# A change to a kernel

A Trainium2 kernel in raw Bass. Each change is traced through the code before it is run; then its result is given, and at the end why.

## The inputs

The reference program's inputs, by name, type and shape:

~~~text
x: float32 [1250, 512]
src: int32 [21250]
dst: int32 [21250]
edge_weight: float32 [21250]
L0_gnn_weight: float32 [512, 512]
L0_gnn_bias: float32 [512]
L0_mix_W_in: float32 [512, 512]
L0_mix_b_in: float32 [512]
L0_mix_Wq: float32 [64, 32]
L0_mix_Wk: float32 [64, 32]
L0_mix_Wv: float32 [64, 64]
L0_mix_W_out: float32 [512, 512]
L0_mix_b_out: float32 [512]
L0_ffn_attn_w: float32 [512, 1]
L0_ffn_attn_b: float32 [1]
L0_ffn_gate_w: float32 [512, 8]
L0_ffn_gate_b: float32 [8]
L0_ffn_w1: float32 [8, 512, 256]
L0_ffn_b1: float32 [8, 256]
L0_ffn_w2: float32 [8, 256, 512]
L0_ffn_b2: float32 [8, 512]
~~~

## The kernel

This version passes the check below. Parts that the changes do not touch are left out, as marked.

~~~python
from contextlib import ExitStack
import numpy as np
import concourse.bass as bass
from concourse import mybir
ALU = mybir.AluOpType
ACT = mybir.ActivationFunctionType
AX = mybir.AxisListType
F32, F16, BF16 = mybir.dt.float32, mybir.dt.float16, mybir.dt.bfloat16
I32, U32 = mybir.dt.int32, mybir.dt.uint32
P = 128
EPS = 1e-5
FAR = -1e30
def build(nc, x, src, dst, edge_weight, gnn_w, gnn_b, w_in, b_in, wq, wk, wv, w_out, b_out,
          attn_w, attn_b, gate_w, gate_b, w1, b1, w2, b2, out):
    N, D = x.shape
    NE = src.shape[0]
    HD, SL = wq.shape
    NH = D // HD
    NX, _, H = w1.shape
    T = (N + P - 1) // P
    NP = T * P
    TAIL = N - (T - 1) * P
    C = D // P
    HC = H // P
    RB = 16
    SEG = P // RB
    SPAN = NP // SEG
    BY_SPAN = (1 << 21) // SPAN + 1
    NB = NP // RB
    WIN = 3
    WE = WIN * P
    NT = NB * WIN
    GB = 512 // SPAN
    NG = (NB + GB - 1) // GB
    EP = 125
    EC = NE // EP
    LOW = 8
    BH = NB // LOW
# ... lines 39 to 41 left out
    Q = 4
    RING = 3
    SLOTS = [2, 1, 1] * T + [3, 3, 4, 4, 3, 3]
    assert sum(SLOTS) * Q == NT
    adj = nc.dram_tensor("adjacency", (NP, NP), F32).ap()
    adj_blocks = adj.rearrange("(b r) (h l) -> b (r h) l", r=RB, h=SEG)
    ctx = ExitStack()
    with ctx:
        def sb(name, shape, dt=F32):
            return ctx.enter_context(nc.sbuf_tensor(name, shape, dt))
        def sem(name):
            return ctx.enter_context(nc.semaphore(name))
        bank = [ctx.enter_context(nc.psum_tensor(f"bank{i}", [P, 512], F32)) for i in range(8)]
        ident = sb("ident", [P, P])
        ones = sb("ones", [P, P])
        iota_i = sb("iota_i", [P, SPAN], I32)
# ... lines 58 to 68 left out
        xn = sb("xn", [P, T, D])
        support = sb("support", [P, T, D])
        w_in_sb = sb("w_in_sb", [P, C, D])
        w_vo = sb("w_vo", [P, C, D])
# ... lines 73 to 105 left out
        q_t = sb("q_t", [P, 2, NP])
        k_max_t = sb("k_max_t", [P, 2])
        k_inv = sb("k_inv", [P, 2])
        mid_t = sb("mid_t", [P, C, P])
        def carve(space, at, rows, dims, dt=F32):
            n = int(np.prod(dims))
            words = n if dt in (F32, I32) else (n + 1) // 2
            flat = space[0:rows, at:at + words]
            if dt is not F32:
                flat = flat.bitcast(dt)
            names = [f"d{i}" for i in range(len(dims))]
            view = flat[:, 0:n].rearrange(f"p ({' '.join(names)}) -> p {' '.join(names)}",
                                          **dict(zip(names[1:], dims[1:]))) if len(dims) > 1 else flat
            return view, at + words
        adj_space = sb("adj_space", [P, T * NP])
        AT = adj_space[:].rearrange("p (t n) -> p t n", t=T)
        at = 0
        w_gnn, at = carve(adj_space, at, P, [C, D])
        w_out_sb, at = carve(adj_space, at, P, [C, D])
        w_in_t, at = carve(adj_space, at, P, [C, D])
        w_qk, at = carve(adj_space, at, P, [C, D])
        hot_hi, at = carve(adj_space, at, EP, [EC, BH], BF16)
        below_lo, at = carve(adj_space, at, EP, [EC, LOW + 1], BF16)
        dst_w, at = carve(adj_space, at, NB, [WE], I32)
        src_w, at = carve(adj_space, at, NB, [WE], I32)
        t_i, at = carve(adj_space, at, NB, [4, WE], I32)
        key_w, at = carve(adj_space, at, NB, [WE])
        assert at <= T * NP
        x2_space = sb("x2_space", [P, C * NP])
        x2_t = x2_space[:].rearrange("p (c n) -> p c n", c=C)
        k_sb, at = carve(x2_space, 0, P, [T, D // 2])
        b_out_b = x2_space[:, at:at + D]
        kxn, at = carve(x2_space, at, P, [2, D])
        kxn_t, at = carve(x2_space, at, P, [C, 2, P])
        place_w, at = carve(x2_space, at, NB, [WE])
        assert at <= C * NP
        hot_space = sb("hot_space", [P, (RING * (3 * P + SPAN) + 2 * P) * Q // 2])
        hot_row, at = carve(hot_space, 0, P, [RING, 3, P, Q], BF16)
        hot_col, at = carve(hot_space, at, P, [RING, SPAN, Q], BF16)
        hot_key, at = carve(hot_space, at, P, [2, P, Q], BF16)
        wgt_r = stage[:].rearrange("p a b n -> p (a b n)")[:, 0:NT]
        junk, at = carve(hot_space, 0, P, [D])
        pool_acc, at = carve(hot_space, at, P, [D])
        pool_add, at = carve(hot_space, at, P, [2, D])
        x_t_space = sb("x_t_space", [P, 2 * C * P])
        x_t, _ = carve(x_t_space, 0, P, [2, C, P])
        k_diag, at = carve(x_t_space, 0, P, [2, P])
        k_max, at = carve(x_t_space, at, P, [D // 2])
        z_sb, _ = carve(x_t_space, 0, P, [2, D])
        s = {}
        def S(name):
            if name not in s:
                s[name] = sem(name)
            return s[name]
        XT, SUP, QK, QT = [[(k, t) for t in range(T)] for k in ("x_t", "support", "qk", "q_t")]
        uses = [
            ["count", "edges"] + [("adj", g) for g in range(0, NG, 2)]
            + [("expert", i) for i in range(0, 2 * T, 4)],
            ["start", "weights"] + ["covered"] + [("adj", g) for g in range(1, NG, 2)]
            + [("expert", i) for i in range(1, 2 * T, 4)],
            ["two_vt", ("w_in_t", 0), ("w_in_t", 2), "b_qk_row"] + XT + ["k_max_t"]
            + [("x2_t", m) for m in range(0, T, 2)] + ["score_max"] + [("expert", i) for i in range(2, 2 * T, 4)],
            [("w_in_t", 1), ("w_in_t", 3), "b_qk"] + QT + ["k_max_b"]
            + [("x2_t", m) for m in range(1, T, 2)] + ["score_b"] + [("expert", i) for i in range(3, 2 * T, 4)],
            [("w_vo", 0), ("w_qk", 0)] + SUP[0::2] + [("kxn", 0), "mid_t"] + [("out", m) for m in range(0, T, 4)]
            + ["pooled"] + [("hid", i) for i in range(0, 12, 4)],
            [("w_vo", 1), ("w_qk", 1)] + SUP[1::2] + [("kxn", 1), ("z", 0)] + [("out", m) for m in range(1, T, 4)]
            + ["gates"] + [("hid", i) for i in range(1, 12, 4)],
            [("w_vo", 2), ("w_qk", 2)] + QK[0::2] + ["k_sum", ("kxn_t", 0), ("z", 1)]
            + [("out", m) for m in range(2, T, 4)] + ["gates_b"] + [("hid", i) for i in range(2, 12, 4)],
            [("w_vo", 3), ("w_qk", 3)] + QK[1::2] + [("kxn_t", 1)] + [("out", m) for m in range(3, T, 4)]
            + [("hid", i) for i in range(3, 12, 4)],
        ]
        turn = {use: (b, n) for b, keys in enumerate(uses) for n, use in enumerate(keys)}
        filled = [sem(f"filled{b}") for b in range(8)]
        drained = [sem(f"drained{b}") for b in range(8)]
        def pt(use):
            return bank[turn[use][0]]
        def wait_free(eng, use):
            b, n = turn[use]
            if n:
                eng.wait_ge(drained[b], n)
        def wait_filled(eng, use):
            b, n = turn[use]
            eng.wait_ge(filled[b], n + 1)
        def wait_drained(eng, use):
            b, n = turn[use]
            eng.wait_ge(drained[b], n + 1)
        def groups_ended(before, after):
            ends = [min((g + 1) * GB, NB) * WIN for g in range(NG)]
            return [g for g in range(NG) if before < ends[g] <= after]
        def slot_tiles(k):
            return Q * sum(SLOTS[:k]), Q * sum(SLOTS[:k + 1])
# ... lines 199 to 202 left out
        tiny = sb("tiny", [P, 64])
        gw_sb = sb("gw_sb", [P, C, NX])
        gb_row = sb("gb_row", [1, NX])
        pooled = sb("pooled", [P, C])
        gate_b2 = sb("gate_b2", [P, 2])
        neg = sb("neg", [P, 2 * T + 1])
        fade = sb("fade", [P, T, 2])
        pool_sum = sb("pool_sum", [P, 1])
        pool_share = sb("pool_share", [P, 1])
        hid = AT[:, 0:4, :]
        e_w1 = AT[:, 4:6, 0:C * H].rearrange("p e (c h) -> p e c h", c=C)
        e_w2 = AT[:, 6:8, 0:HC * D].rearrange("p e (c n) -> p e c n", c=HC)
        e_b2 = AT[:, 8, 0:2 * D].rearrange("p (e n) -> p e n", e=2)
        e_b1 = tiny[:, 32:32 + 2 * HC].rearrange("p (e c) -> p e c", e=2)
        pre = support[:, 0:4, :]
        post = support[:, 4:8, :]
        rep_iota = stage[:, 0, 0, 0:P]
        rep_row = stage[:, 0, 1, 0:P]
        rep_col = stage[:, 0, 2, :]
        rep_acc = stage[:, 1, 0, :]
        rep_key, at = carve(hot_space, 0, EP, [EC])
        rep_place, at = carve(hot_space, at, EP, [EC])
        block = ctx.enter_context(nc.Block())
        @block.sync
        def _(sp):
            as_list = lambda a: a.rearrange("(p c) -> p c", p=EP)
            sp.dma_start(dst_all[:], as_list(dst)).then_inc(S("dst_in"), 16)
            sp.wait_ge(S("x_pad"), 1)
            third = T // 3
            for i in range(3):
                sp.dma_start(x_sb[:, third * i:third * (i + 1), :],
                             x[P * third * i:P * third * (i + 1), :].rearrange("(t p) d -> p t d", p=P)
                             ).then_inc(S(f"x_in{i}"), 16)
            sp.dma_start(x_sb[0:TAIL, T - 1, :], x[P * (T - 1):N, :]).then_inc(S("x_tail"), 16)
            sp.dma_start(w_gnn[:], gnn_w.rearrange("(c p) n -> p c n", p=P)).then_inc(S("w_gnn_in"), 16)
            sp.dma_start(src_all[:], as_list(src)).then_inc(S("list_in"), 16)
            sp.dma_start(w_all[:], as_list(edge_weight)).then_inc(S("list_in"), 16)
            sp.dma_start(b_sum[:], gnn_b.partition_broadcast(P)).then_inc(S("b_sum_in"), 16)
            sp.dma_start(b_out_b, b_out.partition_broadcast(P)).then_inc(S("b_sum_in"), 16)
            sp.dma_start(aw_b[:], attn_w.rearrange("d o -> (d o)").partition_broadcast(P)).then_inc(S("gate_in"), 16)
            sp.dma_start(ab_b[:], attn_b.partition_broadcast(P)).then_inc(S("gate_in"), 16)
            sp.dma_start(gw_sb[:], gate_w.rearrange("(c p) e -> p c e", p=P)).then_inc(S("gate_in"), 16)
            sp.dma_start(gb_row[:], gate_b.rearrange("(o e) -> o e", o=1)).then_inc(S("gate_in"), 16)
            for g in range(NG):
                nb = min(GB, NB - g * GB)
                wait_drained(sp, ("adj", g))
                sp.dma_start(adj_blocks[g * GB:g * GB + nb].rearrange("b q l -> q b l"),
                             stage[:, g % 2, 0:nb, :]).then_inc(S(f"adj_out{g % 2}"), 16)
            for half in range(2):
                sp.wait_ge(S(f"adj_out{half}"), 16 * ((NG + 1 - half) // 2))
            sp.wait_ge(S("missing_known"), 1)
            missing = sp.value_load(missing_i[0:1, 0:1], min_val=-NE, max_val=NE)
            with sp.If(missing != 0):
                with sp.Fori(0, NB) as b:
                    sp.wait_ge(S("block_summed"), b + 1)
                    sp.dma_start(adj_blocks[bass.ds(b, 1)].rearrange("b q l -> q (b l)"),
                                 rep_acc[:]).then_inc(S("block_out"), 16)
                sp.wait_ge(S("block_out"), 16 * NB)
            with sp.Else():
                sp.nop()
            for k in range(T):
                sp.dma_start(AT[:, k, :], adj[P * k:P * (k + 1), :]).then_inc(S(f"adj_in{k}"), 16)
            sp.wait_ge(S("chosen"), 1)
            wait_filled(sp, ("out", T - 1))
            for e in range(2):
                ex = sp.value_load(g_idx[0:1, e:e + 1], min_val=0, max_val=NX - 1)
                sp.dma_start(e_w1[:, e], w1[bass.ds(ex, 1)].rearrange("e (c p) h -> p (e c) h", p=P)
                             ).then_inc(S(f"w1_in{e}"), 16)
                sp.dma_start(e_b1[:, e, :], b1[bass.ds(ex, 1)].rearrange("e (p c) -> p (e c)", p=P)
                             ).then_inc(S(f"b1_in{e}"), 16)
                sp.dma_start(e_w2[:, e], w2[bass.ds(ex, 1)].rearrange("e (p c) h -> p (e c) h", p=P)
                             ).then_inc(S(f"w2_in{e}"), 16)
                sp.dma_start(e_b2[:, e, :], b2[bass.ds(ex, 1)].rearrange("e n -> (e n)").partition_broadcast(P)
                             ).then_inc(S(f"b2_in{e}"), 16)
            for m in range(T):
                rows = P if m < T - 1 else TAIL
                sp.wait_ge(S("y_ready"), m + 1)
                sp.dma_start(out[P * m:P * m + rows, :], x_sb[0:rows, m, :]).then_inc(S("y_out"), 16)
            sp.wait_ge(S("y_out"), 16 * T)
        @block.gpsimd
        def _(pool):
            pool.memset(x_sb[:, T - 1, :], 0.0).then_inc(S("x_pad"), 1)
            pool.iota(iota_i[:], [[1, SPAN]], base=0, channel_multiplier=0).then_inc(S("iota_i"), 1)
            pool.iota(part_i[:], [[0, 1]], base=0, channel_multiplier=1).then_inc(S("iota_i"), 1)
            pool.memset(two_qk[:], 0.0).then_inc(S("two_zero"), 1)
            pool.memset(two_v[:], 0.0).then_inc(S("two_zero"), 1)
            pool.memset(ident[:], 0.0).then_inc(S("const0"), 1)
            pool.memset(is_high[:], 0.0).then_inc(S("const0"), 1)
            pool.memset(above_high[:], 1.0).then_inc(S("const0"), 1)
            pool.memset(tail_far[:], 0.0).then_inc(S("const0"), 1)
            pool.wait_ge(S("const0"), 4)
            pool.affine_select(out=ident[:], in_=ident[:], compare_op=ALU.not_equal, fill=1.0, base=0,
                               pattern=[[-1, P]], channel_multiplier=1).then_inc(S("ident"), 1)
            pool.affine_select(out=is_high[:], in_=is_high[:], compare_op=ALU.not_equal, fill=1.0, base=0,
                               pattern=[[1, BH], [0, LOW]], channel_multiplier=-1).then_inc(S("digits"), 1)
            pool.affine_select(out=above_high[:], in_=above_high[:], compare_op=ALU.is_gt, fill=0.0, base=0,
                               pattern=[[1, BH], [0, LOW]], channel_multiplier=-1).then_inc(S("digits"), 1)
            pool.affine_select(out=tail_far[:], in_=tail_far[:], compare_op=ALU.is_ge, fill=FAR, base=TAIL - 1,
                               pattern=[[0, 1]], channel_multiplier=-1).then_inc(S("const"), 1)
            pool.memset(ones[:], 1.0).then_inc(S("const"), 1)
            pool.memset(mid_t[:], 0.0).then_inc(S("const"), 1)
            pool.wait_ge(S("starts"), 1)
            for dst_sb, table in ((dst_w, dst), (src_w, src), (wgt_w, edge_weight)):
                pool.indirect_dma_start(out=dst_sb[:], out_offset=None, in_=table.rearrange("(e o) -> e o", o=1),
                                        in_offset=bass.IndirectOffsetOnAxis(ap=start_u[:], axis=0)
                                        ).then_inc(S("window_in"), 16)
            pool.wait_ge(S("b_sum_in"), 32)
            pool.tensor_tensor(b_sum[:], b_sum[:], b_out_b, ALU.add).then_inc(S("b_sum"), 1)
            pool.wait_ge(S("b_sum"), 1)
            pool.wait_ge(S("normed"), T)
            for t in range(T):
                pool.tensor_tensor(x_sb[:, t, :], x_sb[:, t, :], b_sum[:], ALU.add).then_inc(S("x_biased"), 1)
        @block.tensor
        def _(pe):
            mm = nc.tensor.matmul
            def end(ins, use):
                ins.then_inc(filled[turn[use][0]], 1)
# ... lines 320 to 394 left out
            def turn_q(t):
                wait_free(pe, ("q_t", t))
                pe.wait_ge(S("q_ready"), t + 1)
                for h in range(2):
                    last = nc.tensor.transpose(pt(("q_t", t))[:, P * h:P * h + P],
                                               q_buf[:, t % 4, P * h:P * h + P], ident[:])
                end(last, ("q_t", t))
# ... lines 402 to 472 left out
                        last = nc.tensor.transpose(pt(("kxn_t", i))[:, (2 * j + h) * P:(2 * j + h + 1) * P],
                                                   kxn[:, h, P * c:P * c + P], ident[:])
# ... lines 475 to 490 left out
            def turn_x2(m):
                wait_free(pe, ("x2_t", m))
                pe.wait_ge(S("normed2"), m + 1)
                for c in range(C):
                    last = nc.tensor.transpose(pt(("x2_t", m))[:, P * c:P * c + P],
                                               xn[:, m, P * c:P * c + P], ident[:])
                end(last, ("x2_t", m))
            for m in range(T + 2):
                if m < T:
                    wait_free(pe, ("out", m))
                    for k in range(T):
                        if m == 0:
                            pe.wait_ge(S(f"adj_in{k}"), 16)
                            wait_drained(pe, ("support", k))
                        mm(pt(("out", m))[:], AT[:, k, P * m:P * m + P], support[:, k, :], start=(k == 0), stop=False)
                    if m == 0:
                        wait_drained(pe, ("q_t", T - 1))
                    for h in range(2):
                        if m == 0:
# ... lines 510 to 513 left out
                if m >= 2:
                    turn_x2(m - 2)
            wait_free(pe, "score_max")
            pe.wait_ge(S("score_top"), T)
            end(nc.tensor.transpose(pt("score_max")[0:1, 0:P], neg[:, 2 * T:2 * T + 1], ident[:]), "score_max")
            wait_drained(pe, "score_max")
            wait_free(pe, "score_b")
            end(mm(pt("score_b")[:, 0:1], ones[0:1, :], tiny[0:1, 1:2], start=True, stop=True), "score_b")
            pe.wait_ge(S("pool_share"), 1)
# ... lines 523 to 526 left out
            end(mm(pt("pooled")[0:1, 8:9], pool_share[:], pool_sum[:], start=True, stop=True), "pooled")
            wait_drained(pe, "pooled")
            wait_free(pe, "gates")
            for c in range(C):
                last = mm(pt("gates")[0:1, 0:NX], pooled[:, c:c + 1], gw_sb[:, c, :], start=(c == 0), stop=(c == C - 1))
            end(last, "gates")
            pe.wait_ge(S("shares"), 1)
            wait_free(pe, "gates_b")
            end(mm(pt("gates_b")[:, 0:2], ones[0:1, :], tiny[0:1, 24:26], start=True, stop=True), "gates_b")
            for i in range(12):
                e, half, chunk = i // 6, i // 3 % 2, i % 3
                n0, n1 = 512 * chunk, min(512 * (chunk + 1), NP)
                wait_free(pe, ("hid", i))
                if i % 6 == 0:
                    pe.wait_ge(S(f"w1_in{e}"), 16)
                    for m in (T - 1, T - 2):
                        wait_drained(pe, ("x2_t", m))
                for c in range(C):
                    last = mm(pt(("hid", i))[:, 0:n1 - n0], e_w1[:, e, c, half:H:HC], x2_t[:, c, n0:n1],
                              start=(c == 0), stop=(c == C - 1))
                end(last, ("hid", i))
            for m in range(T):
                for e in range(2):
                    use = ("expert", 2 * m + e)
                    wait_free(pe, use)
                    if m == 0:
                        pe.wait_ge(S(f"w2_in{e}"), 16)
                        for i in range(6 * e, 6 * e + 6):
                            wait_drained(pe, ("hid", i))
                    for c in range(HC):
                        last = mm(pt(use)[:], hid[:, 2 * e + c, P * m:P * m + P], e_w2[:, e, c, :],
                                  start=(c == 0), stop=(c == HC - 1))
                    end(last, use)
        @block.scalar
        def _(act):
            cp = nc.scalar.copy
            def drain(use, out_ap, in_ap):
                wait_filled(act, use)
                cp(out_ap, in_ap).then_inc(drained[turn[use][0]], 1)
            def drain_x2(m):
                wait_filled(act, ("x2_t", m))
                cp(x2_t[:, :, P * m:P * m + P], pt(("x2_t", m))[:].rearrange("p (c n) -> p c n", c=C)
                   ).then_inc(drained[turn[("x2_t", m)][0]], 1)
            def pool_tile(t):
                if t == 0:
                    return
                act.wait_ge(S("score_top"), t + 1)
                nc.scalar.activation(fade[:, t, :], neg[:, 2 * t:2 * t + 2], ACT.Exp, bias=neg[:, 2 * t + 2:2 * t + 3],
                                     scale=-1.0).then_inc(S("fade"), 1)
                act.wait_ge(S("fade"), t)
                if t >= 3:
                    act.wait_ge(S("pool_added"), 2 * (t - 2))
                nc.scalar.activation(pool_add[:, t % 2, :], xn[:, t, :], ACT.Identity, scale=fade[:, t, 1:2]
                                     ).then_inc(S("pool_add"), 1)
            act.dma_start(w_in_sb[:], w_in.rearrange("(c p) n -> p c n", p=P)).then_inc(S("w_in_in"), 16)
            act.wait_ge(S("two_zero"), 2)
            for i in range(2):
                act.dma_start(two_qk[HD * i:HD * i + HD, 0, i, :], wq).then_inc(S("two_in"), 16)
                act.dma_start(two_qk[HD * i:HD * i + HD, 1, i, :], wk).then_inc(S("two_in"), 16)
                act.dma_start(two_v[HD * i:HD * i + HD, HD * i:HD * i + HD], wv).then_inc(S("two_in"), 16)
            act.dma_start(w_out_sb[:], w_out.rearrange("(c p) n -> p c n", p=P)).then_inc(S("w_out_in"), 16)
            act.dma_start(b_in_col[:], b_in.rearrange("(c p) -> p c", p=P),
                          allow_slow_non_contiguous=True).then_inc(S("b_in_in"), 16)
            drain("two_vt", two_vt[:], pt("two_vt")[:, 0:P])
            for p in range(C):
                drain(("w_in_t", p), w_in_t[:, p, :], pt(("w_in_t", p))[:])
            act.wait_ge(S("variances"), 1)
            act.wait_ge(S("eps"), 1)
            nc.scalar.activation(spread[:], moments[:, :, 1], ACT.Sqrt, bias=eps[:]).then_inc(S("spread"), 1)
            for p in range(C):
# ... lines 597 to 601 left out
            def groups(k):
                for g in groups_ended(*slot_tiles(k)):
                    nb = min(GB, NB - g * GB)
                    if g >= 2:
                        act.wait_ge(S(f"adj_out{g % 2}"), 16 * (g // 2))
                    drain(("adj", g), stage[:, g % 2, 0:nb, :].rearrange("p b l -> p (b l)"),
                          pt(("adj", g))[:, 0:nb * SPAN])
            for t in range(T + 2):
                if t < T:
                    if t >= 2:
                        wait_filled(act, ("qk", t - 2))
                    drain(("x_t", t), x_t[:, t % 2].rearrange("p c n -> p (c n)"), pt(("x_t", t))[:])
                    groups(3 * t)
# ... lines 615 to 617 left out
                if 1 <= t <= T:
                    act.wait_ge(S("q_less"), t)
                    nc.scalar.activation(q_buf[:, (t - 1) % 4, :], q_buf[:, (t - 1) % 4, :], ACT.Exp
                                         ).then_inc(S("q_exp"), 1)
                if t >= 2:
                    wait_filled(act, ("q_t", t - 2))
                    cp(q_t[:, :, P * (t - 2):P * (t - 1)],
                       pt(("q_t", t - 2))[:, 0:2 * P].rearrange("p (h n) -> p h n", h=2)
                       ).then_inc(drained[turn[("q_t", t - 2)][0]], 1)
            groups(3 * T)
            groups(3 * T + 1)
            act.wait_ge(S("k_less"), 1)
            nc.scalar.activation(k_sb[:], k_sb[:], ACT.Exp).then_inc(S("k_exp"), 1)
            for k in range(3 * T + 2, len(SLOTS)):
# ... lines 632 to 636 left out
            for m in range(T):
                act.wait_ge(S("moments2"), m + 1)
                nc.scalar.activation(spread[:, m:m + 1], moments[:, m, 1:2], ACT.Sqrt, bias=eps[:]
                                     ).then_inc(S("spread2"), 1)
# ... lines 641 to 646 left out
            pool_tile(T - 1)
            act.wait_ge(S("score_far"), 1)
            nc.scalar.activation(pool_share[:], neg[:, 2 * T:2 * T + 1], ACT.Exp, bias=tiny[:, 2:3], scale=-1.0
                                 ).then_inc(S("pool_share"), 1)
            act.wait_ge(S("gate_less"), 1)
            nc.scalar.activation(tiny[0:1, 8:8 + NX], tiny[0:1, 8:8 + NX], ACT.Exp, accum_out=tiny[0:1, 5:6]
                                 ).then_inc(S("gate_exp"), 1)
            nc.scalar.activation(tiny[0:1, 16:18], tiny[0:1, 16:18], ACT.Exp).then_inc(S("gate_exp"), 1)
            for i in range(12):
                e, half, chunk = i // 6, i // 3 % 2, i % 3
                n0, n1 = 512 * chunk, min(512 * (chunk + 1), NP)
                wait_filled(act, ("hid", i))
                if i % 6 == 0:
                    act.wait_ge(S(f"b1_in{e}"), 16)
                nc.scalar.activation(hid[:, 2 * e + half, n0:n1], pt(("hid", i))[:, 0:n1 - n0], ACT.Gelu,
                                     bias=e_b1[:, e, half:half + 1]).then_inc(drained[turn[("hid", i)][0]], 1)
            for i in range(2 * T):
                act.wait_ge(S("pre"), i + 1)
                if i >= 4:
                    act.wait_ge(S("y_ready"), (i - 4) // 2 + 1)
                nc.scalar.activation(post[:, i % 4, :], pre[:, i % 4, :], ACT.Gelu).then_inc(S("post"), 1)
        @block.vector
        def _(v):
            link_count = [0]
            def link(ins):
                link_count[0] += 1
                ins.then_inc(S("v_link"), 1)
                v.wait_ge(S("v_link"), link_count[0])
# ... lines 675 to 695 left out
            def moments_of(t):
                link(nc.vector.bn_stats(stats[:, t, :], x_sb[:, t, :]))
                return nc.vector.bn_aggr(moments[:, t, :], stats[:, t, :])
# ... lines 699 to 701 left out
            wait_filled(v, "count")
            nc.vector.tensor_copy(count_sb[:], pt("count")[0:BH, 0:LOW + 1]).then_inc(drained[0], 1)
            wait_filled(v, "start")
            link(tt(start_parts[:], pt("start")[0:NB, 0:LOW], low_mask[0:NB, :], ALU.mult))
            link(tr(start_f[:, 0:1], start_parts[:], AX.X, ALU.add))
            tt(start_f[:, 1:2], start_f[:, 0:1], pt("start")[0:NB, 16:17], ALU.add).then_inc(drained[1], 1)
            wait_drained(v, "start")
            ts(start_u[:], start_f[:, 1:2], float(NE - WE), None, ALU.min).then_inc(S("starts"), 1)
# ... lines 710 to 786 left out
            def share_q(t):
                v.wait_ge(S("q_exp"), t + 1)
                q = q_buf[:, t % 4, :].rearrange("p (h s) -> p h s", h=NH)
                link(tr(q_red[:, t, 1, :], q, AX.X, ALU.add))
                link(nc.vector.reciprocal(q_red[:, t, 2, :], q_red[:, t, 1, :]))
                tt(q, q, q_red[:, t, 2, :].unsqueeze(2).to_broadcast([P, NH, SL]), ALU.mult
                   ).then_inc(S("q_ready"), 1)
# ... lines 794 to 826 left out
            with v.If(missing != 0):
# ... lines 828 to 841 left out
                with v.Fori(0, NB) as b:
# ... lines 843 to 845 left out
                    with v.Fori(0, EC) as c:
# ... lines 847 to 850 left out
                        v.wait_ge(S("rep_done"), b * EC + c + 1)
                        tt(rep_acc, rep_acc, bank[0][:, 0:SPAN], ALU.add).then_inc(S("rep_added"), 1)
                        v.wait_ge(S("rep_added"), b * EC + c + 1)
                        v.nop()
# ... lines 855 to 859 left out
            wait_filled(v, "k_sum")
            nc.vector.reciprocal(k_inv[:], pt("k_sum")[:, 0:2]).then_inc(drained[turn["k_sum"][0]], 1)
            wait_drained(v, "k_sum")
            v.wait_ge(S("b_sum"), 1)
            for h in range(2):
                wait_filled(v, ("kxn", h))
                ts(kxn[:, h, :], pt(("kxn", h))[:], k_inv[:, h:h + 1], None, ALU.mult
                   ).then_inc(drained[turn[("kxn", h)][0]], 1)
            wait_filled(v, "mid_t")
            v.wait_ge(S("b_in_in"), 16)
            for p in range(C):
                for i in range(2):
# ... lines 872 to 875 left out
                    if (p, i) == (C - 1, 1):
                        last.then_inc(drained[turn["mid_t"][0]], 1)
                    else:
                        link(last)
            def pool_update(t):
                v.wait_ge(S("pool_add"), t)
                if t == 1:
                    before, total = xn[:, 0, :], ones[:, 0:1]
                else:
                    before, total = pool_acc, pool_sum[:]
                    v.wait_ge(S("pool_added"), 2 * (t - 1))
                nc.vector.scalar_tensor_tensor(out=pool_acc, in0=before, scalar=fade[:, t, 0:1],
                                               in1=pool_add[:, t % 2, :], op0=ALU.mult, op1=ALU.add
                                               ).then_inc(S("pool_added"), 1)
                nc.vector.scalar_tensor_tensor(out=pool_sum[:], in0=total, scalar=fade[:, t, 0:1],
                                               in1=fade[:, t, 1:2], op0=ALU.mult, op1=ALU.add
                                               ).then_inc(S("pool_added"), 1)
            v.wait_ge(S("x_biased"), T)
            v.wait_ge(S("gate_in"), 64)
            for m in range(T + 1):
                if m < T:
                    wait_filled(v, ("out", m))
                    tt(x_sb[:, m, :], x_sb[:, m, :], pt(("out", m))[:], ALU.add
                       ).then_inc(drained[turn[("out", m)][0]], 1)
                    wait_drained(v, ("out", m))
                    moments_of(m).then_inc(S("moments2"), 1)
# ... lines 902 to 915 left out
                    before = 2 * t if t else 1
                    tt(neg[:, 2 * t + 2:2 * t + 3], neg[:, before:before + 1], neg[:, 2 * t + 1:2 * t + 2], ALU.min
                       ).then_inc(S("score_top"), 1)
                    v.wait_ge(S("score_top"), t + 1)
                    if t >= 2:
                        pool_update(t - 1)
            wait_filled(v, "score_max")
            tr(tiny[0:1, 1:2], pt("score_max")[0:1, 0:P], AX.X, ALU.min).then_inc(drained[turn["score_max"][0]], 1)
            pool_update(T - 1)
            wait_filled(v, "score_b")
            nc.vector.tensor_copy(tiny[:, 2:3], pt("score_b")[:, 0:1]).then_inc(drained[turn["score_b"][0]], 1)
            wait_drained(v, "score_b")
            v.sem_inc(S("score_far"), 1)
            wait_filled(v, "pooled")
            nc.vector.tensor_copy(pooled[:], pt("pooled")[:, 0:C]).then_inc(S("pooled"), 1)
            nc.vector.reciprocal(tiny[0:1, 4:5], pt("pooled")[0:1, 8:9]).then_inc(drained[turn["pooled"][0]], 1)
            wait_drained(v, "pooled")
            wait_filled(v, "gates")
            nc.vector.scalar_tensor_tensor(out=tiny[0:1, 8:8 + NX], in0=pt("gates")[0:1, 0:NX], scalar=tiny[0:1, 4:5],
                                           in1=gb_row[:], op0=ALU.mult, op1=ALU.add
                                           ).then_inc(drained[turn["gates"][0]], 1)
            wait_drained(v, "gates")
            link(nc.vector.max(tiny[0:1, 16:24], tiny[0:1, 8:8 + NX]))
            nc.vector.max_index(g_idx[:], tiny[0:1, 16:24], tiny[0:1, 8:8 + NX]).then_inc(S("chosen"), 1)
            link(nc.vector.tensor_copy(tiny[0:1, 6:7], tiny[0:1, 16:17]))
            v.wait_ge(S("chosen"), 1)
            ts(tiny[0:1, 8:24], tiny[0:1, 8:24], tiny[0:1, 6:7], None, ALU.subtract).then_inc(S("gate_less"), 1)
            v.wait_ge(S("gate_exp"), 2)
            link(nc.vector.reciprocal(tiny[0:1, 7:8], tiny[0:1, 5:6]))
            link(ts(tiny[0:1, 16:18], tiny[0:1, 16:18], tiny[0:1, 7:8], None, ALU.mult))
            link(tt(tiny[0:1, 26:27], tiny[0:1, 16:17], tiny[0:1, 17:18], ALU.add))
            link(ts(tiny[0:1, 26:27], tiny[0:1, 26:27], 1e-9, None, ALU.add))
            link(nc.vector.reciprocal(tiny[0:1, 27:28], tiny[0:1, 26:27]))
            ts(tiny[0:1, 24:26], tiny[0:1, 16:18], tiny[0:1, 27:28], None, ALU.mult).then_inc(S("shares"), 1)
            wait_filled(v, "gates_b")
            nc.vector.tensor_copy(gate_b2[:], pt("gates_b")[:, 0:2]).then_inc(drained[turn["gates_b"][0]], 1)
            wait_drained(v, "gates_b")
            def combine(m):
                v.wait_ge(S("post"), 2 * m + 2)
                link(nc.vector.scalar_tensor_tensor(out=x_sb[:, m, :], in0=post[:, 2 * m % 4, :], scalar=gate_b2[:, 0:1],
                                                    in1=x_sb[:, m, :], op0=ALU.mult, op1=ALU.add))
                nc.vector.scalar_tensor_tensor(out=x_sb[:, m, :], in0=post[:, (2 * m + 1) % 4, :],
                                               scalar=gate_b2[:, 1:2], in1=x_sb[:, m, :], op0=ALU.mult,
                                               op1=ALU.add).then_inc(S("y_ready"), 1)
            for m in range(T):
                for e in range(2):
                    i = 2 * m + e
                    wait_filled(v, ("expert", i))
                    if m == 0:
                        v.wait_ge(S(f"b2_in{e}"), 16)
                    if i >= 4:
                        v.wait_ge(S("post"), i - 3)
                    tt(pre[:, i % 4, :], pt(("expert", i))[:], e_b2[:, e, :], ALU.add
                       ).then_inc(drained[turn[("expert", i)][0]], 1)
                    wait_drained(v, ("expert", i))
                    v.sem_inc(S("pre"), 1)
                if m >= 1:
                    combine(m - 1)
            combine(T - 1)
_INS = ["x", "src", "dst", "edge_weight", "L0_gnn_weight", "L0_gnn_bias", "L0_mix_W_in", "L0_mix_b_in", "L0_mix_Wq",
        "L0_mix_Wk", "L0_mix_Wv", "L0_mix_W_out", "L0_mix_b_out", "L0_ffn_attn_w", "L0_ffn_attn_b", "L0_ffn_gate_w",
        "L0_ffn_gate_b", "L0_ffn_w1", "L0_ffn_b1", "L0_ffn_w2", "L0_ffn_b2"]
def kernel(**inputs):
# ... lines 979 to 982 left out
    for name in _INS:
        a = np.ascontiguousarray(inputs[name])
        arrays[f"in_{name}"] = a
        args.append(nc.dram_tensor(f"in_{name}", a.shape, mybir.dt.from_np(a.dtype), kind="ExternalInput").ap())
    shape = tuple(inputs["x"].shape)
    args.append(nc.dram_tensor("out_y", shape, F32, kind="ExternalOutput").ap())
# ... lines 989 to 992 left out
~~~

## The check

Each version is built for the chip and then run in the instruction-level simulator with its race detector on. The run must end, and the outputs must be finite and agree with the reference within bounds. A version can fail by a data race, a semaphore race, a deadlock, NaN or inf, wrong values, a read of memory that it has not written, or a refusal by the build. The simulator fills memory that was never written with NaN and refuses most reads of bytes that still belong to an earlier tile.

## Change 1, to the kernel above

~~~diff
--- before.py
+++ after.py
@@ -7,6 +7,7 @@
 AX = mybir.AxisListType
 F32, F16, BF16 = mybir.dt.float32, mybir.dt.float16, mybir.dt.bfloat16
 I32, U32 = mybir.dt.int32, mybir.dt.uint32
+F32R = mybir.dt.float32r
 P = 128
 EPS = 1e-5
 FAR = -1e30
@@ -47,8 +48,13 @@
     adj_blocks = adj.rearrange("(b r) (h l) -> b (r h) l", r=RB, h=SEG)
     ctx = ExitStack()
     with ctx:
+        place = {}
         def sb(name, shape, dt=F32):
-            return ctx.enter_context(nc.sbuf_tensor(name, shape, dt))
+            tensor = ctx.enter_context(nc.sbuf_tensor(name, shape, dt))
+            place[name] = nc.sbuf_base - int(np.prod(shape[1:])) * (2 if dt in (F16, BF16) else 4)
+            return tensor
+        def over(name, shape, dt, space, at=0):
+            return nc.alloc_sbuf_tensor_at(name, shape, dt, offset=place[space] + at)
         def sem(name):
             return ctx.enter_context(nc.semaphore(name))
         bank = [ctx.enter_context(nc.psum_tensor(f"bank{i}", [P, 512], F32)) for i in range(8)]
@@ -132,7 +138,6 @@
         key_w, at = carve(adj_space, at, NB, [WE])
         assert at <= T * NP
         x2_space = sb("x2_space", [P, C * NP])
-        x2_t = x2_space[:].rearrange("p (c n) -> p c n", c=C)
         k_sb, at = carve(x2_space, 0, P, [T, D // 2])
         b_out_b = x2_space[:, at:at + D]
         kxn, at = carve(x2_space, at, P, [2, D])
@@ -164,16 +169,16 @@
             ["start", "weights"] + ["covered"] + [("adj", g) for g in range(1, NG, 2)]
             + [("expert", i) for i in range(1, 2 * T, 4)],
             ["two_vt", ("w_in_t", 0), ("w_in_t", 2), "b_qk_row"] + XT + ["k_max_t"]
-            + [("x2_t", m) for m in range(0, T, 2)] + ["score_max"] + [("expert", i) for i in range(2, 2 * T, 4)],
+            + [("x2_t", m) for m in range(0, T, 2)]  + [("expert", i) for i in range(2, 2 * T, 4)],
             [("w_in_t", 1), ("w_in_t", 3), "b_qk"] + QT + ["k_max_b"]
-            + [("x2_t", m) for m in range(1, T, 2)] + ["score_b"] + [("expert", i) for i in range(3, 2 * T, 4)],
+            + [("x2_t", m) for m in range(1, T, 2)]  + [("expert", i) for i in range(3, 2 * T, 4)],
             [("w_vo", 0), ("w_qk", 0)] + SUP[0::2] + [("kxn", 0), "mid_t"] + [("out", m) for m in range(0, T, 4)]
             + ["pooled"] + [("hid", i) for i in range(0, 12, 4)],
             [("w_vo", 1), ("w_qk", 1)] + SUP[1::2] + [("kxn", 1), ("z", 0)] + [("out", m) for m in range(1, T, 4)]
             + ["gates"] + [("hid", i) for i in range(1, 12, 4)],
             [("w_vo", 2), ("w_qk", 2)] + QK[0::2] + ["k_sum", ("kxn_t", 0), ("z", 1)]
-            + [("out", m) for m in range(2, T, 4)] + ["gates_b"] + [("hid", i) for i in range(2, 12, 4)],
-            [("w_vo", 3), ("w_qk", 3)] + QK[1::2] + [("kxn_t", 1)] + [("out", m) for m in range(3, T, 4)]
+            + [("out", m) for m in range(2, T, 4)] + ["score_max", "gates_b"] + [("hid", i) for i in range(2, 12, 4)],
+            [("w_vo", 3), ("w_qk", 3)] + QK[1::2] + [("kxn_t", 1)] + [("out", m) for m in range(3, T, 4)] + ["score_b"]
             + [("hid", i) for i in range(3, 12, 4)],
         ]
         turn = {use: (b, n) for b, keys in enumerate(uses) for n, use in enumerate(keys)}
@@ -209,13 +214,22 @@
         fade = sb("fade", [P, T, 2])
         pool_sum = sb("pool_sum", [P, 1])
         pool_share = sb("pool_share", [P, 1])
-        hid = AT[:, 0:4, :]
-        e_w1 = AT[:, 4:6, 0:C * H].rearrange("p e (c h) -> p e c h", c=C)
-        e_w2 = AT[:, 6:8, 0:HC * D].rearrange("p e (c n) -> p e c n", c=HC)
-        e_b2 = AT[:, 8, 0:2 * D].rearrange("p (e n) -> p e n", e=2)
+        x2_hi = over("x2_hi", [P, C, NP], F32R, "adj_space")
+        x2_lo = over("x2_lo", [P, C, NP], F32R, "adj_space", 4 * C * NP)
+        assert 2 * C < T
+        e_w1 = AT[:, 2 * C:2 * C + 2, 0:C * H].rearrange("p e (c h) -> p e c h", c=C)
+        e_w2 = over("e_w2", [P, 2, HC, D], F32, "w_in_sb")
+        e_b2 = over("e_b2", [P, 2, D], F32, "w_vo")
         e_b1 = tiny[:, 32:32 + 2 * HC].rearrange("p (e c) -> p e c", e=2)
-        pre = support[:, 0:4, :]
-        post = support[:, 4:8, :]
+        w1_hi = over("w1_hi", [P, 2, HC, C, P], F32R, "x2_space")
+        w1_lo = over("w1_lo", [P, 2, HC, C, P], F32R, "x2_space", 8 * C * H)
+        w2_hi = over("w2_hi", [P, 2, HC, D], F32R, "q_t")
+        w2_lo = over("w2_lo", [P, 2, HC, D], F32R, "hot_space")
+        hid_hi = over("hid_hi", [P, 2 * HC, NP], F32R, "xn")
+        hid_lo = over("hid_lo", [P, 2 * HC, NP], F32R, "support")
+        hid = over("hid", [P, 2, 512], F32, "x_t_space")
+        pre = over("pre", [P, 4, D], F32, "adj_space")
+        post = over("post", [P, 4, D], F32, "adj_space", 16 * D)
         rep_iota = stage[:, 0, 0, 0:P]
         rep_row = stage[:, 0, 1, 0:P]
         rep_col = stage[:, 0, 2, :]
@@ -530,32 +544,39 @@
             for c in range(C):
                 last = mm(pt("gates")[0:1, 0:NX], pooled[:, c:c + 1], gw_sb[:, c, :], start=(c == 0), stop=(c == C - 1))
             end(last, "gates")
-            pe.wait_ge(S("shares"), 1)
-            wait_free(pe, "gates_b")
-            end(mm(pt("gates_b")[:, 0:2], ones[0:1, :], tiny[0:1, 24:26], start=True, stop=True), "gates_b")
             for i in range(12):
                 e, half, chunk = i // 6, i // 3 % 2, i % 3
                 n0, n1 = 512 * chunk, min(512 * (chunk + 1), NP)
                 wait_free(pe, ("hid", i))
                 if i % 6 == 0:
-                    pe.wait_ge(S(f"w1_in{e}"), 16)
                     for m in (T - 1, T - 2):
                         wait_drained(pe, ("x2_t", m))
-                for c in range(C):
-                    last = mm(pt(("hid", i))[:, 0:n1 - n0], e_w1[:, e, c, half:H:HC], x2_t[:, c, n0:n1],
-                              start=(c == 0), stop=(c == C - 1))
+                for w, x2 in ((w1_hi, x2_hi), (w1_hi, x2_lo), (w1_lo, x2_hi)):
+                    if w is w1_hi and x2 is x2_hi:
+                        pe.wait_ge(S("w1_hi"), 2 * e + half + 1)
+                    if w is w1_lo:
+                        pe.wait_ge(S("w1_lo"), 2 * e + half + 1)
+                    for c in range(C):
+                        last = mm(pt(("hid", i))[:, 0:n1 - n0], w[:, e, half, c, :], x2[:, c, n0:n1],
+                                  start=(w is w1_hi and x2 is x2_hi and c == 0), stop=(w is w1_lo and c == C - 1))
                 end(last, ("hid", i))
+                if i == 1:
+                    pe.wait_ge(S("shares"), 1)
+                    wait_free(pe, "gates_b")
+                    end(mm(pt("gates_b")[:, 0:2], ones[0:1, :], tiny[0:1, 24:26], start=True, stop=True), "gates_b")
             for m in range(T):
                 for e in range(2):
                     use = ("expert", 2 * m + e)
                     wait_free(pe, use)
                     if m == 0:
-                        pe.wait_ge(S(f"w2_in{e}"), 16)
-                        for i in range(6 * e, 6 * e + 6):
-                            wait_drained(pe, ("hid", i))
-                    for c in range(HC):
-                        last = mm(pt(use)[:], hid[:, 2 * e + c, P * m:P * m + P], e_w2[:, e, c, :],
-                                  start=(c == 0), stop=(c == HC - 1))
+                        pe.wait_ge(S("w2_hi"), e + 1)
+                        pe.wait_ge(S("w2_lo"), e + 1)
+                        pe.wait_ge(S("hid_lo"), 6 * e + 6)
+                    for a, w in ((hid_hi, w2_hi), (hid_lo, w2_hi), (hid_hi, w2_lo)):
+                        for c in range(HC):
+                            last = mm(pt(use)[:], a[:, HC * e + c, P * m:P * m + P], w[:, e, c, :],
+                                      start=(a is hid_hi and w is w2_hi and c == 0),
+                                      stop=(w is w2_lo and c == HC - 1))
                     end(last, use)
         @block.scalar
         def _(act):
@@ -565,8 +586,8 @@
                 cp(out_ap, in_ap).then_inc(drained[turn[use][0]], 1)
             def drain_x2(m):
                 wait_filled(act, ("x2_t", m))
-                cp(x2_t[:, :, P * m:P * m + P], pt(("x2_t", m))[:].rearrange("p (c n) -> p c n", c=C)
-                   ).then_inc(drained[turn[("x2_t", m)][0]], 1)
+                cp(x2_hi[:, :, P * m:P * m + P], pt(("x2_t", m))[:].rearrange("p (c n) -> p c n", c=C)
+                   ).then_inc(S("x2_hi"), 1)
             def pool_tile(t):
                 if t == 0:
                     return
@@ -652,14 +673,30 @@
             nc.scalar.activation(tiny[0:1, 8:8 + NX], tiny[0:1, 8:8 + NX], ACT.Exp, accum_out=tiny[0:1, 5:6]
                                  ).then_inc(S("gate_exp"), 1)
             nc.scalar.activation(tiny[0:1, 16:18], tiny[0:1, 16:18], ACT.Exp).then_inc(S("gate_exp"), 1)
+            def round_w1(e):
+                act.wait_ge(S(f"w1_in{e}"), 16)
+                for half in range(HC):
+                    cp(w1_hi[:, e, half], e_w1[:, e, :, half:H:HC]).then_inc(S("w1_hi"), 1)
+            def round_w2(e):
+                act.wait_ge(S(f"w2_in{e}"), 16)
+                cp(w2_hi[:, e], e_w2[:, e]).then_inc(S("w2_hi"), 1)
+            round_w1(0)
             for i in range(12):
                 e, half, chunk = i // 6, i // 3 % 2, i % 3
                 n0, n1 = 512 * chunk, min(512 * (chunk + 1), NP)
                 wait_filled(act, ("hid", i))
                 if i % 6 == 0:
                     act.wait_ge(S(f"b1_in{e}"), 16)
-                nc.scalar.activation(hid[:, 2 * e + half, n0:n1], pt(("hid", i))[:, 0:n1 - n0], ACT.Gelu,
+                if i >= 2:
+                    act.wait_ge(S("hid_lo"), i - 1)
+                nc.scalar.activation(hid[:, i % 2, 0:n1 - n0], pt(("hid", i))[:, 0:n1 - n0], ACT.Gelu,
                                      bias=e_b1[:, e, half:half + 1]).then_inc(drained[turn[("hid", i)][0]], 1)
+                wait_drained(act, ("hid", i))
+                cp(hid_hi[:, HC * e + half, n0:n1], hid[:, i % 2, 0:n1 - n0]).then_inc(S("hid_hi"), 1)
+                if i == 1:
+                    round_w1(1)
+                if i in (3, 5):
+                    round_w2(i // 4)
             for i in range(2 * T):
                 act.wait_ge(S("pre"), i + 1)
                 if i >= 4:
@@ -890,6 +927,11 @@
                 nc.vector.scalar_tensor_tensor(out=pool_sum[:], in0=total, scalar=fade[:, t, 0:1],
                                                in1=fade[:, t, 1:2], op0=ALU.mult, op1=ALU.add
                                                ).then_inc(S("pool_added"), 1)
+            def rest_x2(m):
+                v.wait_ge(S("x2_hi"), m + 1)
+                tt(x2_lo[:, :, P * m:P * m + P], pt(("x2_t", m))[:].rearrange("p (c n) -> p c n", c=C),
+                   x2_hi[:, :, P * m:P * m + P].bitcast(F32), ALU.subtract
+                   ).then_inc(drained[turn[("x2_t", m)][0]], 1)
             v.wait_ge(S("x_biased"), T)
             v.wait_ge(S("gate_in"), 64)
             for m in range(T + 1):
@@ -919,6 +961,8 @@
                     v.wait_ge(S("score_top"), t + 1)
                     if t >= 2:
                         pool_update(t - 1)
+                if 2 <= m < T:
+                    rest_x2(m - 2)
             wait_filled(v, "score_max")
             tr(tiny[0:1, 1:2], pt("score_max")[0:1, 0:P], AX.X, ALU.min).then_inc(drained[turn["score_max"][0]], 1)
             pool_update(T - 1)
@@ -926,6 +970,8 @@
             nc.vector.tensor_copy(tiny[:, 2:3], pt("score_b")[:, 0:1]).then_inc(drained[turn["score_b"][0]], 1)
             wait_drained(v, "score_b")
             v.sem_inc(S("score_far"), 1)
+            rest_x2(T - 2)
+            rest_x2(T - 1)
             wait_filled(v, "pooled")
             nc.vector.tensor_copy(pooled[:], pt("pooled")[:, 0:C]).then_inc(S("pooled"), 1)
             nc.vector.reciprocal(tiny[0:1, 4:5], pt("pooled")[0:1, 8:9]).then_inc(drained[turn["pooled"][0]], 1)
@@ -947,6 +993,26 @@
             link(ts(tiny[0:1, 26:27], tiny[0:1, 26:27], 1e-9, None, ALU.add))
             link(nc.vector.reciprocal(tiny[0:1, 27:28], tiny[0:1, 26:27]))
             ts(tiny[0:1, 24:26], tiny[0:1, 16:18], tiny[0:1, 27:28], None, ALU.mult).then_inc(S("shares"), 1)
+            def rest_w1(e):
+                for half in range(HC):
+                    v.wait_ge(S("w1_hi"), 2 * e + half + 1)
+                    tt(w1_lo[:, e, half], e_w1[:, e, :, half:H:HC], w1_hi[:, e, half].bitcast(F32), ALU.subtract
+                       ).then_inc(S("w1_lo"), 1)
+            def rest_w2(e):
+                v.wait_ge(S("w2_hi"), e + 1)
+                tt(w2_lo[:, e], e_w2[:, e], w2_hi[:, e].bitcast(F32), ALU.subtract).then_inc(S("w2_lo"), 1)
+            rest_w1(0)
+            for i in range(12):
+                e, half, chunk = i // 6, i // 3 % 2, i % 3
+                n0, n1 = 512 * chunk, min(512 * (chunk + 1), NP)
+                v.wait_ge(S("hid_hi"), i + 1)
+                wait_drained(v, ("hid", i))
+                tt(hid_lo[:, HC * e + half, n0:n1], hid[:, i % 2, 0:n1 - n0],
+                   hid_hi[:, HC * e + half, n0:n1].bitcast(F32), ALU.subtract).then_inc(S("hid_lo"), 1)
+                if i == 1:
+                    rest_w1(1)
+                if i in (3, 5):
+                    rest_w2(i // 4)
             wait_filled(v, "gates_b")
             nc.vector.tensor_copy(gate_b2[:], pt("gates_b")[:, 0:2]).then_inc(drained[turn["gates_b"][0]], 1)
             wait_drained(v, "gates_b")
~~~

### Trace

1. Hunks in order.
 - `F32R` is added.
 - `sb` records `place[name]`, and `over` allocates by address.
 - `x2_t` is removed.
 - In `uses`, `score_max` moves from bank 2 to bank 6, before `gates_b`. `score_b` moves from bank 3 to bank 7.
 - `x2_hi`, `x2_lo`, `e_w1`, `e_w2`, `e_b2`, `w1_hi/lo`, `w2_hi/lo`, `hid_hi/lo`, `hid`, `pre` and `post` are laid over older tensors.
 - On PE, the hid and expert matmuls become three products, and `gates_b` moves after hid 1.
 - On ScalarE, `drain_x2` writes `x2_hi` and increments `x2_hi`. `round_w1`, `round_w2` and the `hid_hi` copy are new.
 - On VectorE, `rest_x2`, `rest_w1`, `rest_w2` and a 12-trip `hid_lo` loop are new.

2. Sizes. `sum(SLOTS) * Q == NT` gives 4(4T+20) = 24T, so T=10 and NP=1280. A full `bank` matches D=512, so C=4. `hid = AT[:, 0:4, :]` with `2 * e + c` gives HC=2, H=256. `assert 2 * C < T` is 8 < 10. `e_w1` takes AT rows 8 and 9, with 1024 of 1280 words used.

3. Do the overlays fit?
 - `x2_hi` is 5120 words at 0 and `x2_lo` 5120 at 5120, ending at 10240, where AT row 8 begins.
 - `w1_hi` and `w1_lo` are 2048 words each; `8 * C * H` = 8192 bytes is the end of `w1_hi`. They total 4096 of 5120.
 - `w2_hi` is 2048 in `q_t`'s 2560. `w2_lo` is 2048 in hot_space's (3*544+256)*2 = 3776.
 - `hid_hi` and `hid_lo` are 5120 each, exactly `xn` and `support`.
 - `hid` is 1024 in 1024. `e_w2` is 2048 in 2048.
 - All fit. Every named base is a tensor made with `sb`, and its byte size is a multiple of 32.

4. Can ScalarE overwrite AT while out matmuls still read it? `x2_hi[:, c, P*m:P*m+P]` is AT row c, columns of block m. `AT[:, k, P * m:P * m + P]` is read only by out(m). `turn_x2(m - 2)` comes after out(m) on PE, and matmuls complete in order. Block m-2 is therefore dead when written: at loop m=2 block 0, at m=6 block 4, at m=11 block 9. `x2_lo` touches rows 4..7 of the same columns. The overlay is ordered by `wait_filled(act, ("x2_t", m))`.

5. Other overlay lifetimes.
 - The weight DMAs follow `wait_filled(sp, ("out", T - 1))`, which is later than the printed PE uses of AT and the early weights. Readers in left-out lines are not visible.
 - `hid` covers `z_sb`, last needed by out; hid 0 is filled later.
 - `hid_hi` covers `xn`, last read on PE by `turn_x2(9)`, before hid 0. ScalarE's own `pool_tile(T - 1)` and VectorE's `pool_update(1)` are ordered through `score_far` and `gate_less`.
 - `w2_lo` covers `pool_acc` and `pool_add`; VectorE has passed `wait_filled(v, "pooled")` first.
 - `pre` and `post` cover `x2_hi`; the first `pre` write follows expert 0 filled, and PE order puts all hid matmuls before it.
 - No conflict is found here.

6. Is each operand legal? `x2_lo` subtracts one PSUM input and one SBUF input. `w1_lo`, `w2_lo` and `hid_lo` have two SBUF inputs, both starting at partition 0. The Trainium skill's PSUM page allows at most one PSUM tensor input on VectorE, and that holds. `e_w1[:, e, :, half:H:HC]` is [P,4,128], which equals `w1_hi[:, e, half]`. Both operands of each matmul are F32R with F32 PSUM. The first product starts the group with c=0 and the `w1_lo` product closes it; no other group is open in that bank.

7. x2 turns. Bank 2 holds x2_t 0,2,4,6,8 and bank 3 the odd ones. PE's turn of x2_t 2 (loop m=4) needs x2_t 0 drained, which `rest_x2(0)` does in VectorE's trip m=2. x2_t 8 (m=10) needs x2_t 6, drained in trip 8. x2_t 9 needs x2_t 7, drained in trip 9. `rest_x2(8)` and `rest_x2(9)` come after score_b, and PE's pooled does not wait for them. `score_max` on bank 6 needs out 6 drained, and `score_b` on bank 7 needs out 7; VectorE does both. The calls of `drain_x2` are in left-out lines. From the printed lines this part advances.

8. Gate section. VectorE runs chosen, `gate_less`, waits `gate_exp` 2 and increments `shares`. ScalarE gives both increments before `round_w1(0)`. `shares` therefore arrives, and `rest_w1(0)` waits for `w1_hi` 1 and 2, both given by `round_w1(0)`.

9. hid 0 and hid 1. Bank 4's previous use is `pooled`, drained; bank 5's is `gates`, drained. PE fills hid 0 after `w1_hi` 1 and `w1_lo` 1, and then hid 1. ScalarE writes `hid` slots 0 and 1 and raises `hid_hi` to 1 and 2. VectorE raises `hid_lo` to 1 and 2. At i=1 ScalarE runs `round_w1(1)` and VectorE `rest_w1(1)`, which meet. PE passes `pe.wait_ge(S("shares"), 1)`, has score_max drained on bank 6, and fills `gates_b`.

10. hid 2. Who frees its bank? Bank 6 lists `["score_max", "gates_b"] + [("hid", i) for i in range(2, 12, 4)]`, so hid 2 comes directly after `gates_b`. `wait_free(pe, ("hid", 2))` waits `drained[6] >= n`, which counts every earlier use, `gates_b` included. The only increment for that use is VectorE's `tensor_copy(gate_b2[:], ...)` with `.then_inc(drained[turn["gates_b"][0]], 1)`.

11. Where does VectorE stand in its program? In the last hunk the order is `rest_w1(0)`, then `for i in range(12):` with `v.wait_ge(S("hid_hi"), i + 1)`, and only after that loop the context line `wait_filled(v, "gates_b")` and the copy. After trip 1 and `rest_w1(1)`, trip i=2 waits `hid_hi >= 3`.

12. Can `hid_hi` reach 3? ScalarE's third increment follows `wait_filled(act, ("hid", 2))`, which needs PE's end of hid 2. PE is held at `drained[6] >= n`, one short. The cycle is: PE waits on VectorE's gates_b copy, VectorE waits on ScalarE's third `hid_hi`, and ScalarE waits on PE's hid 2.

13. Could another increment make up the missing one? Bank 6 uses are drained once each. The x2 drains go to banks 2 and 3, and the hid 0 and 1 drains to banks 4 and 5. ScalarE drains no `gates_b`. Before the change, VectorE had no hid loop ahead of the copy, so the same bank order was free to advance. Nothing printed supplies the increment, and no timing affects it.

14. Other places, briefly. In the expert phase, `hid_lo` thresholds 6 and 12, `w2_hi` 1 and 2, and `w2_lo` 1 and 2 all have producers, but that phase is never reached. A refusal of `over` or `nc.sbuf_base` by the builder cannot be judged from the printed lines.

15. Weighing. The overlays trace as ordered, and no race or unwritten read was found ahead of hid 2. The three-engine cycle at hid 2 holds on every schedule and stops PE, ScalarE and VectorE with the output never stored. The forecast is a deadlock.

Verdict before the run: it deadlocks (chance of passing: 3 in 100).

### Result

The version deadlocked.

~~~text
DeadlockException: Deadlock detected!
simulate(): machine quiescent with 5 timeline(s) still parked — deadlock:
  Core 0: ACT waits for PE, PE waits for ACT.
  The program has branches, so an instruction said to be still to come may never run.
  Core 0: ACT is stuck at I-2777 (EventSemaphore, just before kernel.py:692): filled6 (Sem106) is 14 and must be >= 15. PE I-2167 (Matmult, kernel.py:560) would add 1, but comes 12 instructions after I-2154, where PE is stuck; 2 more instructions would add to it.
  Core 0: PE is stuck at I-2154 (EventSemaphore, just before kernel.py:560): drained6 (Sem114) is 13 and must be >= 14. ACT I-2778 (Activation, kernel.py:692) would add 1, but comes 1 instruction after I-2777, where ACT is stuck; 3 more instructions would add to it.
  Core 0: SP is stuck at I-230 (DMACopy, kernel.py:294): y_ready (Sem150) is 0 and must be >= 1. DVE I-3914 (TensorScalarPtr, kernel.py:1023) would add 1, but comes 34 instructions after I-3857, where DVE is stuck; 9 more instructions would add to it.
  Core 0: PL is stuck at I-4045 (EventSemaphore, just after kernel.py:328): barrier_Pool_Activation_PE_DVE_SP_gather (Sem96) is 0 and must be >= 4. SP I-4042 (Drain, just after kernel.py:294) would add 1, but comes 11 instructions after I-230, where SP is stuck; 3 more instructions would add to it.
  Core 0: DVE is stuck at I-3857 (EventSemaphore, just before kernel.py:1010): hid_hi (Sem201) is 2 and must be >= 3. ACT I-2780 (TensorCopy, kernel.py:695) would add 1, but comes 2 instructions after I-2777, where ACT is stuck; 9 more instructions would add to it.
~~~

## Trying a fix

Step 12 found it: PE's `drained6` at 13 of 14 is hid 2 waiting for the `gates_b` drain, ACT's `filled6` at 14 of 15 is hid 2 unfilled, and DVE's `hid_hi` at 2 of 3 is trip 2. The copy must precede trip 2, yet follow hid 1.

~~~diff
--- before.py
+++ after.py
@@ -1011,10 +1011,10 @@
                    hid_hi[:, HC * e + half, n0:n1].bitcast(F32), ALU.subtract).then_inc(S("hid_lo"), 1)
                 if i == 1:
+                    wait_filled(v, "gates_b")
+                    nc.vector.tensor_copy(gate_b2[:], pt("gates_b")[:, 0:2]).then_inc(drained[turn["gates_b"][0]], 1)
+                    wait_drained(v, "gates_b")
                     rest_w1(1)
                 if i in (3, 5):
                     rest_w2(i // 4)
-            wait_filled(v, "gates_b")
-            nc.vector.tensor_copy(gate_b2[:], pt("gates_b")[:, 0:2]).then_inc(drained[turn["gates_b"][0]], 1)
-            wait_drained(v, "gates_b")
             def combine(m):
                 v.wait_ge(S("post"), 2 * m + 2)
~~~

At trip 1 PE has filled hid 1 and `shares` is up, so `gates_b` fills without further help from VectorE. The copy brings `drained6` to 14, PE fills hid 2, and `hid_hi` can reach 3. Later drains of bank 6 follow PE's own wait, so the counts stay ordered. Remaining risk: the expert phase, with its overlays and F32R products, has never run; its counts and lifetimes trace as sound. Chance of passing: 86 in 100.

The patched version passed the check.

The run confirms the moved copy and everything behind it, including the later hid trips and the expert phase, in the simulator only; the patched version was not run on a chip. The patch cures the cycle and keeps the whole change. It gives up one freedom: `rest_w1(1)` now waits behind `gates_b`. By the printed code the copy could also stand after `rest_w1(1)`, or between `rest_w1(0)` and the loop, since PE fills hid 0, hid 1 and then `gates_b` without a trip of the loop; neither place was run.

## Why change 1 failed

The deciding rule comes from the code: a bank's next use waits for all its earlier drains, so a drain must not stand behind a wait that needs that next use. Before the change, VectorE reached the `gates_b` copy straight after raising `shares`. The semaphores cannot advance on a chip either; the hang page of the Trainium skill names unsatisfiable waits as a cause of hangs (not run).

The trace in hindsight. Steps 10 to 12 decided it, and they hold. Step 13's "the same bank order" is loose: change 1 moved `score_max` into bank 6, while `gates_b` stood directly before hid 2 in both versions. Step 10 left n unvalued; it is 14. The run reached the kernel, so the builder did not refuse `over`, which step 14 left open. Step 7 rested on left-out calls of `drain_x2`, and step 5 on unseen readers; the patched version, with the same overlays, supports both in the simulator only. No second fault showed.

To carry over. When waits are added, in a loop or not, to an engine that also drains a use of a PSUM bank, check that this drain stands in program order before the first wait that depends on the bank's next use.
